# A change to a kernel

A Trainium2 kernel in Tile for eight cores. Each change is traced through the code before it is run; then its result is given, and at the end why.

## The inputs

From the reference program:

~~~python
kernel_name = 'mk_conv_seq_d2_conv_nhwc384_r2_1a9451'
~~~

The reference program's inputs, by name, type and shape, before any split over the cores:

~~~text
x: bfloat16 [8, 32, 32, 192]
L0_conv_w1: bfloat16 [32, 17, 8, 24, 24, 2]
L0_conv_b1: bfloat16 [32, 17, 8, 24, 2]
L0_conv_norm1_w: bfloat16 [192]
L0_conv_norm1_b: bfloat16 [192]
L0_conv_norm2_w: bfloat16 [192]
L0_conv_norm2_b: bfloat16 [192]
L0_conv_mlp_w1: bfloat16 [192, 768]
L0_conv_mlp_b1: bfloat16 [768]
L0_conv_mlp_w2: bfloat16 [768, 192]
L0_conv_mlp_b2: bfloat16 [192]
L1_conv_norm1_scale: bfloat16 [192]
L1_conv_norm1_bias: bfloat16 [192]
L1_conv_Wu: bfloat16 [192, 192]
L1_conv_bu: bfloat16 [192]
L1_conv_Wg: bfloat16 [192, 192]
L1_conv_bg: bfloat16 [192]
L1_conv_A: bfloat16 [192, 192]
L1_conv_norm2_scale: bfloat16 [192]
L1_conv_norm2_bias: bfloat16 [192]
L1_conv_mlp_w1: bfloat16 [192, 768]
L1_conv_mlp_b1: bfloat16 [768]
L1_conv_mlp_w2: bfloat16 [768, 192]
L1_conv_mlp_b2: bfloat16 [192]
~~~

## The kernel

This version passes the check below.

~~~python
import numpy as np
import ml_dtypes
from concourse import mybir, bass
from concourse.corewise_einops import SameChip
from concourse.libnrt import PhysicalAddress, get_dma_mask_from_physical, logical_to_physical_core_id
ACT = mybir.ActivationFunctionType
ALU = mybir.AluOpType
BF = mybir.dt.bfloat16
F32 = mybir.dt.float32
GROUPS = [list(range(8))]
def input_shard_spec():
    core = ("core_a", "core_b", "hbm")
    return {
        "x": (core, None, None, None),
        "L0_conv_w1": (core, None, None, None, None, None),
        "L0_conv_b1": (core, None, None, None, None),
    }
def _constants():
    sp = np.arange(1024)
    y, x = sp // 32, sp % 32
    hh, wf = np.meshgrid(np.arange(32), np.arange(17), indexing="ij")
    theta = 2 * np.pi * (hh[..., None] * y + wf[..., None] * x) / 32.0
    cos, sin = np.cos(theta), np.sin(theta)
    fwd = np.zeros((128, 4, 2, 8, 2, 2, 17))
    low = np.arange(512).reshape(128, 4)
    for par in range(2):
        for c, m in ((0, cos / 32), (1, -sin / 32)):
            for s in range(8):
                for hp in range(2):
                    h = 4 * s + 2 * hp + par
                    fwd[:, :, par, s, c, hp, :] = np.transpose(m[h][:, low], (1, 2, 0))
    fwd = fwd.reshape(128, 4, 2, 544)
    cw = np.zeros(640)
    cw[:544] = np.tile(np.where((np.arange(17) == 0) | (np.arange(17) == 16), 1.0, 2.0), 32)
    cw = np.ascontiguousarray(cw.reshape(5, 128).T).astype(np.float32)
    b = ml_dtypes.bfloat16
    return fwd.astype(b), cw, np.eye(128).astype(b)
def kernel(tc, ins, outs):
    nc = tc.nc
    out = outs[0]
    fwd_np, cw_np, id_np = _constants()
    fwd_d = nc.inline_tensor(fwd_np, "c_fwd")
    cw_d = nc.inline_tensor(cw_np, "c_cw")
    id_d = nc.inline_tensor(id_np, "c_id")
    w1d, b1d = ins["L0_conv_w1"], ins["L0_conv_b1"]
    import contextlib
    with contextlib.ExitStack() as st:
        cp = st.enter_context(tc.sbuf_pool(name="const", bufs=1))
        st_b = contextlib.ExitStack()
        bp_ = st_b.enter_context(tc.sbuf_pool(name="spec", bufs=1))
        ps = st_b.enter_context(tc.psum_pool(name="ps", bufs=6))
        def psum(name, shape=(128, 512), dtype=F32):
            return ps.tile(list(shape), dtype, name=name, tag="ps")
        def psum2(name, shape=(128, 512), dtype=F32):
            return ps.tile(list(shape), dtype, name=name, tag="ps2", bufs=2)
        rx = cp.tile([128, 2, 8, 3, 68], BF, name="rx")
        y1 = cp.tile([128, 2, 2, 8, 68], BF, name="y1")
        og = cp.tile([128, 8, 4, 384], BF, name="og")
        cc = st.enter_context(tc.collective(replica_groups=GROUPS, shared_outs=[rx[:], y1[:], og[:]], sems=10))
        sem = cc.sems
        def peers(arm):
            me = arm.logical % 8
            base = arm.logical - me
            for r in range(8):
                phys = logical_to_physical_core_id(base + r, arm.node_id_4)
                pa = PhysicalAddress.from_phys(phys, node_id=arm.node_id_4)
                yield r, pa, SameChip((phys ^ arm.pa.phys) & 7).queues
        def all_to_all(dst_of, src_of, s, acquire):
            for arm in tc.SwitchCoreId([mybir.EngineType.Pool], n=128):
                me = arm.logical % 8
                tr = [bass.RemoteDMATransfer(dma_engine_mask=q, src=src_of(r),
                                             dst=bass.Dst(dst_of(me), rid=pa.rid, pnc=pa.pnc, write_sem=s.sem))
                      for r, pa, q in peers(arm)]
                cc.remote_dma_fused(tr)
            cc.wait_inc(s, 16, acquire=acquire, expected_ns=2000)
        x_sb = cp.tile([128, 2, 4, 192], BF, name="x_sb")
        fwd = bp_.tile([128, 4, 2, 544], BF, name="fwd")
        cw = cp.tile([128, 5], F32, name="cw")
        rown = cp.tile([4, 128], BF, name="rown")
        ident = cp.tile([128, 128], BF, name="ident")
        zero = cp.tile([128, 512], BF, name="zero")
        eps5 = cp.tile([128, 1], F32, name="eps5")
        dummy = cp.tile([128, 1], F32, name="dummy")
        mhalf = cp.tile([128, 2], F32, name="mhalf")
        inv = cp.tile([128, 2, 5, 4, 128], BF, name="inv")
        rows = cp.tile([6, 192], BF, name="rows")
        brow = cp.tile([97, 1920], BF, name="brow")
        b2 = cp.tile([128, 2, 192], BF, name="b2")
        ma = cp.tile([128, 320], BF, name="ma")
        mb = cp.tile([128, 448], BF, name="mb")
        coln = cp.tile([128, 4], F32, name="coln")
        dcb = cp.tile([128, 2], F32, name="dcb")
        mv0 = cp.tile([128, 4, 2, 2], F32, name="mv0")
        s60 = cp.tile([128, 4, 2, 6], F32, name="s60")
        sd0 = cp.tile([128, 4, 2], F32, name="sd0")
        rs0 = cp.tile([128, 4, 2], F32, name="rs0")
        nm0 = cp.tile([128, 4, 2], F32, name="nm0")
        xs0 = bp_.tile([128, 2, 4, 192], BF, name="xs0")
        sd = bp_.tile([128, 2, 4, 8, 32], BF, name="sd")
        nbz = cp.tile([96, 3, 2, 97], BF, name="nbz")
        xTs = [cp.tile([97, 2, 256], BF, name=f"xT{q}") for q in range(4)]
        bdw = [bp_.tile([128, 68, 4, 32, 2], BF, name=f"bdw{h}") for h in range(2)]
        flat = [t[:].rearrange("p f j o c -> p (f j o c)").bitcast(F32) for t in bdw]
        NZ = 17 * 128
        def warm(n):
            for _ in range(n):
                wp = psum2("wp")
                nc.tensor.matmul(wp[:], lhsT=zero[:, 0:128], rhs=zero[:], start=True, stop=True)
        def clear(eng, h, lo, n):
            if eng is nc.scalar:
                eng.copy(flat[h][:, lo:lo + n], zero[:, 0:2].bitcast(F32).broadcast_to([128, n]))
            else:
                eng.memset(flat[h][:, lo:lo + n], 0.0)
        def load_w(h):
            for j in range(4):
                nc.sync.dma_start(out=bdw[h][32 * j:32 * j + 24, :, j, 0:24, :].rearrange("i f o c -> i f (o c)"),
                                  in_=w1d[:, :, 4 * h + j].rearrange("h w i o c -> i (h w) (o c)"))
                nc.sync.dma_start(out=bdw[h][32 * j + 24:32 * j + 25, :, j, 0:24, :].rearrange("i f o c -> i f (o c)"),
                                  in_=b1d[:, :, 4 * h + j].rearrange("h w o c -> (h w) (o c)").unsqueeze(0))
        def load96(name, n):
            w = cp.tile([96, 2, n], BF, name=f"r_{name}")
            nc.sync.dma_start(out=w[:], in_=ins[name].rearrange("(c p) n -> p c n", c=2))
            return w
        def load_w2(l):
            w2 = cp.tile([128, 6, 192], BF, name=f"w2{l}")
            nc.sync.dma_start(out=w2[:], in_=ins[f"L{l}_conv_mlp_w2"].rearrange("(p k) c -> p k c", p=128))
            return w2
        xin = ins["x"].rearrange("b (T yl) x c -> (b T) (yl x c)", T=2).rearrange("T (p r) -> p T r", p=128)
        ET = mybir.EngineType
        nc.gpsimd.memset(mhalf[:], -0.5)
        for q in range(2):
            clear(nc.gpsimd, 0, q * NZ, NZ)
        for q in range(3):
            clear(nc.gpsimd, 1, q * NZ, NZ)
        nc.gpsimd.memset(nbz[:], 0.0)
        for q in range(4):
            nc.gpsimd.memset(xTs[q][96:97, 0], 1.0)
        with tc.manual_schedule(engines={ET.DVE, ET.Activation, ET.SP}):
            nc.scalar.dma_start(out=x_sb[:, 1].rearrange("p t c -> p (t c)"), in_=xin[:, 1])
            nc.sync.dma_start(out=x_sb[:, 0].rearrange("p t c -> p (t c)"), in_=xin[:, 0])
            nc.scalar.dma_start(out=fwd[:, 2:4], in_=fwd_d[:, 2:4])
            nc.sync.dma_start(out=fwd[:, 0:2], in_=fwd_d[:, 0:2])
            nc.vector.memset(eps5[:], 1e-5)
            nc.vector.memset(zero[:], 0.0)
            nc.vector.memset(rown[:], 0.0)
            nc.vector.memset(rown[0:2].rearrange("r (j i) -> r j i", j=4)[:, :, 24:25], 1.0)
            for k, v in enumerate(("L0_conv_norm1_w", "L0_conv_norm1_b")):
                nc.sync.dma_start(out=rown[2 * k:2 * k + 2].rearrange("r (j i) -> r j i", j=4)[:, :, 0:24],
                                  in_=ins[v].rearrange("(h j i) -> h j i", h=2, j=4))
            nc.sync.dma_start(out=ident[:], in_=id_d[:])
            nc.sync.dma_start(out=cw[:], in_=cw_d[:])
            nc.scalar.activation(dummy[:], eps5[:], ACT.Sqrt)
            warm(18)
            nc.vector.memset(sd[:].rearrange("p a t b i -> p (a t b) i")[:, :, 24:32], 0.0)
            nc.vector.memset(sd[0:1, :, 0, :, 24:25], 32.0)
            clear(nc.vector, 0, 2 * NZ, NZ * 3 // 4)
            clear(nc.scalar, 0, 2 * NZ + NZ * 3 // 4, NZ // 4)
            for k in range(2):
                clear(nc.scalar, 0, 3 * NZ + k * NZ // 2, NZ // 2)
            load_w(0)
            def st0(tl):
                for T in range(2):
                    nc.vector.bn_stats(s60[:, tl, T], x_sb[:, T, tl])
                for T in range(2):
                    nc.vector.bn_aggr(mv0[:, tl, T], s60[:, tl, T])
            def rstd0(tls):
                nc.vector.reciprocal(rs0[:, tls], sd0[:, tls])
                nc.vector.scalar_tensor_tensor(out=nm0[:, tls], in0=mv0[:, tls, :, 0], scalar=-1.0, in1=rs0[:, tls],
                                               op0=ALU.mult, op1=ALU.mult)
            def apply0(tl):
                nc.scalar.activation(xs0[:, 1, tl], x_sb[:, 1, tl], ACT.Identity, scale=rs0[:, tl, 1:2], bias=nm0[:, tl, 1:2])
                nc.vector.tensor_scalar(out=xs0[:, 0, tl], in0=x_sb[:, 0, tl], scalar1=mv0[:, tl, 0, 0:1],
                                        scalar2=rs0[:, tl, 0:1], op0=ALU.subtract, op1=ALU.mult)
            def radix0(tl):
                for a, op in ((0, ALU.add), (1, ALU.subtract)):
                    nc.vector.tensor_tensor(out=sd[:, a, tl, :, 0:24],
                                            in0=xs0[:, 0, tl].rearrange("p (b i) -> p b i", b=8),
                                            in1=xs0[:, 1, tl].rearrange("p (b i) -> p b i", b=8), op=op)
            lo, hi = slice(0, 2), slice(2, 4)
            st0(0)
            st0(1)
            nc.scalar.activation(sd0[:, lo], mv0[:, lo, :, 1], ACT.Sqrt, bias=eps5[:])
            st0(2)
            rstd0(lo)
            apply0(0)
            apply0(1)
            radix0(0)
            st0(3)
            nc.scalar.activation(sd0[:, hi], mv0[:, hi, :, 1], ACT.Sqrt, bias=eps5[:])
            radix0(1)
            rstd0(hi)
            apply0(2)
            apply0(3)
            radix0(2)
            radix0(3)
            for k in range(4):
                clear(nc.scalar, 1, 3 * NZ + k * NZ // 4, NZ // 4)
            tpn = psum2("tpn", (128, 4), BF)
            nc.tensor.transpose(tpn[:], rown[:], ident[0:4, 0:4])
            nc.vector.tensor_copy(out=coln[:], in_=tpn[:])
            nc.vector.tensor_scalar(out=dcb[:], in0=coln[:, 2:4], scalar1=32.0, scalar2=None, op0=ALU.mult)
            for k, v in enumerate(("L0_conv_norm2_w", "L0_conv_norm2_b", "L1_conv_norm1_scale", "L1_conv_norm1_bias",
                                   "L1_conv_norm2_scale", "L1_conv_norm2_bias")):
                nc.sync.dma_start(out=rows[k:k + 1], in_=ins[v][:].unsqueeze(0))
            for l in range(2):
                nc.sync.dma_start(out=b2[:, l], in_=ins[f"L{l}_conv_mlp_b2"][:].unsqueeze(0).broadcast_to([128, 192]))
            load_w(1)
            o = 0
            boff = {}
            for v in ("L0_conv_mlp_b1", "L1_conv_bu", "L1_conv_bg", "L1_conv_mlp_b1"):
                n = ins[v].shape[0]
                nc.sync.dma_start(out=brow[96:97, o:o + n], in_=ins[v][:].unsqueeze(0))
                boff[v] = o
                o += n
            raw10 = load96("L0_conv_mlp_w1", 768)
            w20 = load_w2(0)
            rawg, rawu = load96("L1_conv_Wg", 192), load96("L1_conv_Wu", 192)
            A = ins["L1_conv_A"]
            nc.sync.dma_start(out=ma[:, 0:192], in_=A[0:128])
            nc.sync.dma_start(out=mb[0:64, 0:192], in_=A[128:192])
            nc.sync.dma_start(out=mb[64:128, 256:448], in_=A[128:192])
        tx = bp_.tile([128, 2, 8, 2, 4, 17], BF, name="tx")
        for h in range(2):
            for par in range(2):
                pf = [psum("pf") for _ in range(2)]
                for tl in range(4):
                    for c in range(2):
                        nc.tensor.matmul(pf[c][:, 0:272], lhsT=sd[:, par, tl, 4 * h:4 * h + 4, :].rearrange("p b i -> p (b i)"),
                                         rhs=fwd[:, tl, par].rearrange("p (s c f) -> p c s f", s=8, c=2)[:, c], start=(tl == 0), stop=(tl == 3))
                g = coln[:, h:h + 1]
                for c in range(2):
                    src = pf[c][:, 0:272].rearrange("p (s q w) -> p s q w", s=8, q=2)
                    dst = tx[:, h, :, c, par::2, :]
                    if c == 0:
                        nc.scalar.activation(dst, src, ACT.Copy, scale=g)
                    else:
                        nc.vector.tensor_scalar(out=dst, in0=src, scalar1=g, scalar2=None, op0=ALU.mult)
                    if c == 0 and par == 0:
                        nc.vector.tensor_scalar(out=tx[:, h, 0, 0, 0, 0:1], in0=pf[c][:, 0:1], scalar1=g,
                                                scalar2=dcb[:, h:h + 1], op0=ALU.mult, op1=ALU.add)
            all_to_all(lambda r: rx[:, h, r, 1:3].rearrange("p c f -> p (c f)"),
                       lambda r: tx[:, h, r].rearrange("p c q w -> p (c q w)"), sem[h], [rx[:, h]])
        ty = bp_.tile([128, 2, 2, 8, 2, 34], BF, name="ty")
        o1 = cp.tile([128, 2, 5, 2, 4, 24], BF, name="o1")
        cols = cp.tile([96, 2, 6], F32, name="cols")
        xb = cp.tile([128, 2, 4, 192], F32, name="xb")
        def neg(h):
            nc.vector.tensor_scalar(out=rx[:, h, :, 0, :], in0=rx[:, h, :, 2, :], scalar1=-1.0, scalar2=None, op0=ALU.mult)
        def mix(h, par):
            for hp in range(2):
                pm = psum("pm")
                pv = pm[:, 0:272].rearrange("p (w c b) -> p w c b", w=17, c=2)
                for w in range(17):
                    f = (2 * hp + par) * 17 + w
                    wt = bdw[h][:, f].rearrange("p j o c -> p (j o) c")
                    nc.tensor.matmul(pv[:, w], lhsT=wt[:, :, 0], rhs=rx[:, h, :, 1:3, f].rearrange("p b c -> p c b"),
                                     start=True, stop=False)
                    nc.tensor.matmul(pv[:, w], lhsT=wt[:, :, 1], rhs=rx[:, h, :, 0:2, f].rearrange("p b c -> p c b"),
                                     start=False, stop=True)
                src = pm[:, 0:272].rearrange("p (w c b) -> p b c w", w=17, c=2)
                dst = ty[:, h, par, :, :, 17 * hp:17 * hp + 17]
                if hp == 0:
                    nc.scalar.activation(dst, src, ACT.Relu)
                else:
                    nc.vector.tensor_scalar(out=dst, in0=src, scalar1=0.0, scalar2=None, op0=ALU.max)
            all_to_all(lambda r: y1[:, h, par, r], lambda r: ty[:, h, par, r].rearrange("p c f -> p (c f)"),
                       sem[2 + 2 * h + par], [y1[:, h, par]])
        def turn(h, par):
            tp = psum("tpo", (128, 5, 128), BF)
            for kt in range(5):
                n = 128 if kt < 4 else 32
                nc.tensor.transpose(tp[0:n, kt], y1[:, h, par].rearrange("p r f -> p (r f)")[:, 128 * kt:128 * kt + n], ident[:])
            for n, ks in ((128, slice(0, 4)), (32, slice(4, 5))):
                src = tp[0:n, ks].rearrange("p k (j o) -> p k j o", j=4)[:, :, :, 0:24]
                dst = o1[0:n, par, ks, h]
                if par == 0:
                    nc.vector.tensor_copy(out=dst, in_=src)
                else:
                    nc.scalar.copy(dst, src)
        class Fold:
            def __init__(self, raw, n, l, bias, spread=False):
                self.a = raw, n, l, bias, spread
                self.f = cp.tile([97, 2, 320 if spread else n], BF, name=f"f_{bias}")
            def scale(self):
                raw, n, l, bias, spread = self.a
                f = self.f
                src = [raw[:, c] if spread else raw[:, c].rearrange("i (p k) -> i k p", k=6) for c in range(2)]
                dst = [f[0:96, c, 0:n] if spread else f[0:96, c].rearrange("i (k p) -> i k p", k=6) for c in range(2)]
                nc.scalar.activation(dst[0], src[0], ACT.Copy, scale=cols[:, 0, 2 * l:2 * l + 1])
                nc.vector.tensor_scalar(out=dst[1], in0=src[1], scalar1=cols[:, 1, 2 * l:2 * l + 1], scalar2=None, op0=ALU.mult)
            def shift(self, psum):
                raw, n, l, bias, spread = self.a
                f = self.f
                step = min(n, 384)
                for o in range(0, n, step):
                    pb = psum("pb")
                    for c in range(2):
                        nc.tensor.matmul(pb[0:97, 0:step], lhsT=nbz[:, l, c], rhs=raw[:, c, o:o + step], start=(c == 0), stop=(c == 1))
                    dst, src = f[96:97, 0, o:o + step], pb[96:97, 0:step]
                    add = brow[96:97, boff[bias] + o:boff[bias] + o + step]
                    if not spread:
                        dst = f[96:97, 0].rearrange("i (k p) -> i k p", k=6)[:, :, o // 6:(o + step) // 6]
                        src, add = (v.rearrange("i (p k) -> i k p", k=6) for v in (src, add))
                    nc.vector.tensor_tensor(out=dst, in0=src, in1=add, op=ALU.add)
                if spread:
                    nc.gpsimd.memset(f[:, :, 192:256], 0.0)
                    nc.vector.tensor_copy(out=f[:, 0, 256:320], in_=f[:, 0, 128:192])
                    nc.vector.tensor_copy(out=f[0:96, 1, 256:320], in_=f[0:96, 1, 128:192])
        raw11 = cp.tile([96, 2, 768], BF, name="raw11")
        w21 = cp.tile([128, 6, 192], BF, name="w21")
        fold10 = Fold(raw10, 768, 0, "L0_conv_mlp_b1")
        foldg = Fold(rawg, 192, 1, "L1_conv_bg", True)
        foldu = Fold(rawu, 192, 1, "L1_conv_bu", True)
        fold11 = Fold(raw11, 768, 2, "L1_conv_mlp_b1")
        f10, fg, fu, f11 = fold10.f, foldg.f, foldu.f, fold11.f
        with tc.manual_schedule(engines={ET.PE, ET.DVE, ET.Activation}):
            for c in range(2):
                tpc = psum2("tpc", (96, 6), BF)
                nc.tensor.transpose(tpc[:], rows[:, 96 * c:96 * c + 96], ident[0:6, 0:6])
                nc.vector.tensor_copy(out=cols[:, c], in_=tpc[:])
                nc.vector.tensor_copy(out=nbz[:, :, c, 96], in_=tpc[:, 1::2])
            for par in range(2):
                for kt in range(5):
                    n = 128 if kt < 4 else 32
                    tp = psum("tpi", (128, 4, 128), BF)
                    for tl in range(4):
                        nc.tensor.transpose(tp[0:n, tl], fwd[:, tl, par, 128 * kt:128 * kt + n], ident[:])
                    if kt % 2 == 0:
                        nc.scalar.activation(inv[0:n, par, kt], tp[0:n], ACT.Copy, scale=cw[0:n, kt:kt + 1])
                    else:
                        nc.vector.tensor_scalar(out=inv[0:n, par, kt], in0=tp[0:n], scalar1=cw[0:n, kt:kt + 1], scalar2=None, op0=ALU.mult)
            neg(0)
            mix(0, 0)
            for T in range(2):
                nc.vector.tensor_tensor(out=xb[:, T], in0=x_sb[:, T], in1=b2[:, 0:1].broadcast_to([128, 4, 192]), op=ALU.add)
            mix(0, 1)
            neg(1)
            mix(1, 0)
            turn(0, 0)
            fold10.scale()
            mix(1, 1)
            nc.vector.memset(raw11[0:1, 0, 0:2], 0.0)
            nc.vector.memset(w21[0:1, 0, 0:2], 0.0)
            turn(0, 1)
            fold10.shift(psum2)
            turn(1, 0)
            warm(2)
            turn(1, 1)
        nc.sync.dma_start(out=raw11[:], in_=ins["L1_conv_mlp_w1"].rearrange("(c p) n -> p c n", c=2))
        nc.sync.dma_start(out=w21[:], in_=ins["L1_conv_mlp_w2"].rearrange("(p k) c -> p k c", p=128))
        st_b.close()
        wk = st.enter_context(tc.sbuf_pool(name="work", bufs=1))
        pq = st.enter_context(tc.psum_pool(name="pq", bufs=2))
        def work(name, q, shape, dtype=BF, bufs=1):
            return wk.tile(shape, dtype, name=name, tag=f"{name}{q}", bufs=bufs)
        nc.vector.memset(ma[:, 192:256], 0.0)
        nc.vector.memset(mb[0:64, 192:448], 0.0)
        nc.vector.memset(mb[64:128, 0:192], 0.0)
        nc.vector.tensor_copy(out=ma[:, 256:320], in_=ma[:, 128:192])
        nc.vector.tensor_copy(out=mb[64:128, 192:256], in_=mb[64:128, 384:448])
        def psq(name, q, shape=(128, 512), dtype=F32):
            return pq.tile(list(shape), dtype, name=name, tag=f"ps{q}")
        def norm_T(q, src, eps):
            mv = work("mv", q, [128, 2, 2], F32)
            for t in range(2):
                s6 = work("s6", q, [128, 6], F32, bufs=2)
                nc.vector.bn_stats(s6[:], src[:, t])
                nc.vector.bn_aggr(mv[:, t], s6[:])
            ve = work("ve", q, [128, 2], F32)
            nc.vector.tensor_scalar(out=ve[:], in0=mv[:, :, 1], scalar1=eps, scalar2=None, op0=ALU.add)
            rs = work("rs", q, [128, 2], F32)
            nc.gpsimd.tensor_tensor(out=rs[:], in0=ve[:], in1=mhalf[:], op=ALU.pow)
            xh = work("xh", q, [128, 2, 192], BF)
            nm = work("nm", q, [128, 1], F32)
            nc.vector.scalar_tensor_tensor(out=nm[:], in0=mv[:, 1, 0:1], scalar=-1.0, in1=rs[:, 1:2], op0=ALU.mult, op1=ALU.mult)
            nc.scalar.activation(xh[:, 1], src[:, 1], ACT.Identity, scale=rs[:, 1:2], bias=nm[:])
            nc.vector.tensor_scalar(out=xh[:, 0], in0=src[:, 0], scalar1=mv[:, 0, 0:1], scalar2=rs[:, 0:1],
                                    op0=ALU.subtract, op1=ALU.mult)
            tp = psq("tpx", q, (96, 2, 256), BF)
            for t in range(2):
                for c in range(2):
                    nc.tensor.transpose(tp[:, c, 128 * t:128 * t + 128], xh[:, t, 96 * c:96 * c + 96], ident[:])
            nc.scalar.copy(xTs[q][0:96], tp[:])
            return xTs[q]
        def mlp(q, xT, f, w2, func):
            hid = work("hid", q, [128, 6, 256], BF, bufs=2)
            for kk in range(3):
                ph = psq("ph", q)
                for k in (2 * kk, 2 * kk + 1):
                    ks = slice(128 * k, 128 * k + 128)
                    d = ph[:, 256 * (k % 2):256 * (k % 2) + 256]
                    nc.tensor.matmul(d, lhsT=f[0:97, 0, ks], rhs=xT[0:97, 0], start=True, stop=False)
                    nc.tensor.matmul(d, lhsT=f[0:96, 1, ks], rhs=xT[0:96, 1], start=False, stop=True)
                nc.scalar.activation(hid[:, 2 * kk:2 * kk + 2].rearrange("p k n -> p (k n)"), ph[:], func)
            po = psq("po", q)
            for t in range(2):
                for k in range(6):
                    nc.tensor.matmul(po[:, 192 * t:192 * t + 192], lhsT=hid[:, k, 128 * t:128 * t + 128], rhs=w2[:, k],
                                     start=(k == 0), stop=(k == 5))
            return po[:, 0:384].rearrange("p (t c) -> p t c", t=2)
        def proj(q, f, xT):
            dst = psq("pj", q)
            for c, n in ((0, 97), (1, 96)):
                nc.tensor.matmul(dst[:, 0:256], lhsT=f[0:n, c, 0:128], rhs=xT[0:n, c], start=(c == 0), stop=(c == 1))
            for i, (t, c, n) in enumerate(((0, 0, 97), (0, 1, 96), (1, 0, 97), (1, 1, 96))):
                nc.tensor.matmul(dst[:, 256:384], lhsT=f[0:n, c, 128 + 64 * t:256 + 64 * t], rhs=xT[0:n, c, 128 * t:128 * t + 128],
                                 start=(i == 0), stop=(i == 3))
            return dst[:, 0:384]
        def mat_a(q, src):
            dst = psq("pa", q)
            nc.tensor.matmul(dst[:, 0:256], lhsT=ma[:, 0:128], rhs=src[:, 0:256], start=True, stop=False)
            nc.tensor.matmul(dst[:, 0:128], lhsT=mb[:, 0:128], rhs=src[:, 256:384], start=False, stop=False)
            nc.tensor.matmul(dst[:, 128:256], lhsT=mb[:, 256:384], rhs=src[:, 256:384], start=False, stop=True)
            nc.tensor.matmul(dst[:, 256:384], lhsT=mb[:, 128:256], rhs=src[:, 256:384], start=True, stop=False)
            nc.tensor.matmul(dst[:, 256:384], lhsT=ma[:, 128:256], rhs=src[:, 0:128], start=False, stop=False)
            nc.tensor.matmul(dst[:, 256:384], lhsT=ma[:, 192:320], rhs=src[:, 128:256], start=False, stop=True)
            return dst[:, 0:384]
        xs = [work("xs", q, [128, 2, 192], F32) for q in range(4)]
        x1 = [work("x1", q, [128, 2, 192], F32) for q in range(4)]
        hs, x2, xr2, xT2 = [None] * 4, [None] * 4, [None] * 4, [None] * 4
        for pair in range(2):
            for t in range(2):
                q = 2 * pair + t
                pe = psq("pe", q)
                for par in range(2):
                    for kt in range(5):
                        n = 128 if kt < 4 else 32
                        nc.tensor.matmul(pe[:, 192 * par:192 * par + 192], lhsT=inv[0:n, par, kt, 2 * pair + t],
                                         rhs=o1[0:n, par, kt].rearrange("p h j o -> p (h j o)"), start=(kt == 0), stop=(kt == 4))
                ev = work("ev", q, [128, 192], F32)
                nc.scalar.copy(ev[:], pe[:, 0:192])
                for T, op in ((0, ALU.add), (1, ALU.subtract)):
                    nc.vector.tensor_tensor(out=xs[2 * pair + T][:, t], in0=ev[:], in1=pe[:, 192:384], op=op)
        def chain(q):
            pair, T = q // 2, q % 2
            xT = norm_T(q, xs[q], 1e-5)
            xr = work("xr", q, [128, 2, 192], F32)
            nc.gpsimd.tensor_tensor(out=xr[:], in0=xs[q][:], in1=xb[:, T, 2 * pair:2 * pair + 2], op=ALU.add)
            yield
            po = mlp(q, xT, f10, w20, ACT.Gelu)
            nc.vector.tensor_tensor(out=x1[q][:], in0=po, in1=xr[:], op=ALU.add)
            yield
            xT = norm_T(q, x1[q], 1e-6)
            yield
            pg = proj(q, fg, xT)
            pu = proj(q, fu, xT)
            th = work("th", q, [128, 384])
            nc.scalar.activation(th[:], pg, ACT.Tanh, scale=0.5)
            u = work("u", q, [128, 384])
            nc.scalar.copy(u[:], pu)
            gt = work("gt", q, [128, 384])
            nc.vector.tensor_scalar(out=gt[:], in0=th[:], scalar1=0.5, scalar2=0.5, op0=ALU.mult, op1=ALU.add)
            gu = work("gu", q, [128, 384])
            nc.vector.tensor_tensor(out=gu[:], in0=gt[:], in1=u[:], op=ALU.mult)
            v = work("v", q, [128, 384])
            nc.vector.tensor_tensor(out=v[:], in0=u[:], in1=gu[:], op=ALU.subtract)
            h = v
            yield
            for step in range(7):
                pa = mat_a(q, h)
                he = work("he", q, [128, 384])
                nc.scalar.copy(he[:], pa)
                hm = work("hm", q, [128, 384])
                nc.vector.tensor_tensor(out=hm[:], in0=he[:], in1=gt[:], op=ALU.mult)
                h = work("h", q, [128, 384], BF, bufs=2)
                eng = nc.gpsimd if (q + step) % 3 == 0 else nc.vector
                eng.tensor_tensor(out=h[:], in0=hm[:], in1=v[:], op=ALU.add)
                yield
            tp = psq("tph", q, (128, 2, 192), BF)
            for t in range(2):
                nc.tensor.transpose(tp[:, t, 0:128], h[:, 128 * t:128 * t + 128], ident[:])
            nc.tensor.transpose(tp[:, :, 128:192], h[:, 256:384], ident[:])
            x2 = work("x2", q, [128, 2, 192], F32)
            nc.vector.tensor_tensor(out=x2[:], in0=tp[:], in1=x1[q][:], op=ALU.add)
            xT = norm_T(q, x2, 1e-6)
            xr2 = work("xr2", q, [128, 2, 192], F32)
            nc.gpsimd.tensor_tensor(out=xr2[:], in0=x2[:], in1=b2[:, 1:2].broadcast_to([128, 2, 192]), op=ALU.add)
            yield
            po = mlp(q, xT, f11, w21, ACT.Gelu_apprx_tanh)
            ot = work("ot", q, [128, 2, 192])
            nc.vector.tensor_tensor(out=ot[:], in0=po, in1=xr2[:], op=ALU.add)
            send(q, ot)
            yield
        ov = out.rearrange("b y x c -> b (y x) c").rearrange("b (T p q t) c -> b p q T (t c)", T=2, p=128, q=2)
        def send(q, ot):
            s = sem[6 + q]
            otf = ot[:].rearrange("p t c -> p (t c)")
            for arm in tc.SwitchCoreId([mybir.EngineType.Pool, mybir.EngineType.SP], n=128):
                me = arm.logical % 8
                if me != 0:
                    _, pa, _ = next(peers(arm))
                    mask = get_dma_mask_from_physical(arm.pa.phys, pa.phys)
                    cc.remote_dma_fused([bass.RemoteDMATransfer(
                        dma_engine_mask=mask, src=otf, dst=bass.Dst(og[:, me, q], rid=pa.rid, pnc=pa.pnc, write_sem=s.sem))])
                else:
                    tot = 0
                    for r, pa, _ in peers(arm):
                        if r:
                            tot += bin(get_dma_mask_from_physical(pa.phys, arm.pa.phys)).count("1")
                    nc.sync.dma_start(out=ov[0, :, q // 2, q % 2], in_=otf)
                    cc.wait_inc(s, tot, acquire=[og[:, :, q]])
                    for r in range(1, 8):
                        nc.sync.dma_start(out=ov[r, :, q // 2, q % 2], in_=og[:, r, q])
        chains = [chain(q) for q in range(4)]
        for stage in range(13):
            if stage in (2, 6):
                for k, f in enumerate((foldg, foldu) if stage == 2 else (fold11,)):
                    f.scale()
                    f.shift(lambda n: psq(n, k))
            for c in chains:
                next(c)
~~~

## The check

Each version is built for the chip and then run in the instruction-level simulator with its race detector on. The run must end, and the outputs must be finite and agree with the reference within bounds. A version can fail by a data race, a semaphore race, a deadlock, NaN or inf, wrong values, a read of memory that it has not written, or a refusal by the build. The simulator fills memory that was never written with NaN and refuses most reads of bytes that still belong to an earlier tile. Tile gives a tile its slot at its first write; tiles of one tag take their slots in the order in which the code first writes them, while other ready work may be reordered; a deadlock over slots is found when the kernel is built. The race detector takes semaphore waits and drains, with what follows from them, as order. Queue order serves between TensorE's matmuls and transposes, except in the row-tile case below; on another engine it does not order a compute instruction's write after an earlier compute instruction's read, whatever the distance. It also counts as data races, when nothing orders them, two engines on one PSUM bank and 32-partition quadrant, reads included; two matmuls from different row tiles of one tiling mode into one bank and quadrant; and two Pool instructions in which different Q7 cores both read or both write the same 16 partitions, the cores being counted from each operand's start partition. A wait on an engine's compute instruction covers its earlier compute instructions. Most reads of SBUF or PSUM bytes last written under another tensor's name are refused, padding included.

## Change 1, to the kernel above

~~~diff
--- before.py
+++ after.py
@@ -48,11 +48,11 @@
         cp = st.enter_context(tc.sbuf_pool(name="const", bufs=1))
         st_b = contextlib.ExitStack()
         bp_ = st_b.enter_context(tc.sbuf_pool(name="spec", bufs=1))
-        ps = st_b.enter_context(tc.psum_pool(name="ps", bufs=6))
+        ps = st_b.enter_context(tc.psum_pool(name="ps", bufs=8))
         def psum(name, shape=(128, 512), dtype=F32):
             return ps.tile(list(shape), dtype, name=name, tag="ps")
         def psum2(name, shape=(128, 512), dtype=F32):
-            return ps.tile(list(shape), dtype, name=name, tag="ps2", bufs=2)
+            return ps.tile(list(shape), dtype, name=name, tag="ps")
         rx = cp.tile([128, 2, 8, 3, 68], BF, name="rx")
         y1 = cp.tile([128, 2, 2, 8, 68], BF, name="y1")
         og = cp.tile([128, 8, 4, 384], BF, name="og")
@@ -96,6 +96,7 @@
         rs0 = cp.tile([128, 4, 2], F32, name="rs0")
         nm0 = cp.tile([128, 4, 2], F32, name="nm0")
         xs0 = bp_.tile([128, 2, 4, 192], BF, name="xs0")
+        tx = bp_.tile([128, 2, 8, 2, 4, 17], BF, name="tx")
         sd = bp_.tile([128, 2, 4, 8, 32], BF, name="sd")
         nbz = cp.tile([96, 3, 2, 97], BF, name="nbz")
         xTs = [cp.tile([97, 2, 256], BF, name=f"xT{q}") for q in range(4)]
@@ -132,10 +133,11 @@
             clear(nc.gpsimd, 0, q * NZ, NZ)
         for q in range(3):
             clear(nc.gpsimd, 1, q * NZ, NZ)
+        clear(nc.gpsimd, 1, 3 * NZ, NZ // 2)
         nc.gpsimd.memset(nbz[:], 0.0)
         for q in range(4):
             nc.gpsimd.memset(xTs[q][96:97, 0], 1.0)
-        with tc.manual_schedule(engines={ET.DVE, ET.Activation, ET.SP}):
+        with tc.manual_schedule(engines={ET.DVE, ET.Activation, ET.SP, ET.PE}):
             nc.scalar.dma_start(out=x_sb[:, 1].rearrange("p t c -> p (t c)"), in_=xin[:, 1])
             nc.sync.dma_start(out=x_sb[:, 0].rearrange("p t c -> p (t c)"), in_=xin[:, 0])
             nc.scalar.dma_start(out=fwd[:, 2:4], in_=fwd_d[:, 2:4])
@@ -193,18 +195,38 @@
             apply0(3)
             radix0(2)
             radix0(3)
-            for k in range(4):
-                clear(nc.scalar, 1, 3 * NZ + k * NZ // 4, NZ // 4)
             tpn = psum2("tpn", (128, 4), BF)
             nc.tensor.transpose(tpn[:], rown[:], ident[0:4, 0:4])
             nc.vector.tensor_copy(out=coln[:], in_=tpn[:])
             nc.vector.tensor_scalar(out=dcb[:], in0=coln[:, 2:4], scalar1=32.0, scalar2=None, op0=ALU.mult)
+            for k in range(2):
+                clear(nc.scalar, 1, 3 * NZ + NZ // 2 + k * NZ // 4, NZ // 4)
+            pf = {}
+            for tl in range(4):
+                for h in range(2):
+                    for par in range(2):
+                        for c in range(2):
+                            if tl == 0:
+                                pf[h, par, c] = psum("pf")
+                            nc.tensor.matmul(pf[h, par, c][:, 0:272], lhsT=sd[:, par, tl, 4 * h:4 * h + 4, :].rearrange("p b i -> p (b i)"),
+                                             rhs=fwd[:, tl, par].rearrange("p (s c f) -> p c s f", s=8, c=2)[:, c], start=(tl == 0), stop=(tl == 3))
+            for h in range(2):
+                g = coln[:, h:h + 1]
+                for par in range(2):
+                    for c in range(2):
+                        src = pf[h, par, c][:, 0:272].rearrange("p (s q w) -> p s q w", s=8, q=2)
+                        dst = tx[:, h, :, c, par::2, :]
+                        if c == 0:
+                            nc.scalar.activation(dst, src, ACT.Copy, scale=g)
+                        else:
+                            nc.vector.tensor_scalar(out=dst, in0=src, scalar1=g, scalar2=None, op0=ALU.mult)
+                nc.scalar.activation(tx[:, h, 0, 0, 0, 0:1], pf[h, 0, 0][:, 0:1], ACT.Identity, scale=g, bias=dcb[:, h:h + 1])
+            load_w(1)
             for k, v in enumerate(("L0_conv_norm2_w", "L0_conv_norm2_b", "L1_conv_norm1_scale", "L1_conv_norm1_bias",
                                    "L1_conv_norm2_scale", "L1_conv_norm2_bias")):
                 nc.sync.dma_start(out=rows[k:k + 1], in_=ins[v][:].unsqueeze(0))
             for l in range(2):
                 nc.sync.dma_start(out=b2[:, l], in_=ins[f"L{l}_conv_mlp_b2"][:].unsqueeze(0).broadcast_to([128, 192]))
-            load_w(1)
             o = 0
             boff = {}
             for v in ("L0_conv_mlp_b1", "L1_conv_bu", "L1_conv_bg", "L1_conv_mlp_b1"):
@@ -219,25 +241,7 @@
             nc.sync.dma_start(out=ma[:, 0:192], in_=A[0:128])
             nc.sync.dma_start(out=mb[0:64, 0:192], in_=A[128:192])
             nc.sync.dma_start(out=mb[64:128, 256:448], in_=A[128:192])
-        tx = bp_.tile([128, 2, 8, 2, 4, 17], BF, name="tx")
         for h in range(2):
-            for par in range(2):
-                pf = [psum("pf") for _ in range(2)]
-                for tl in range(4):
-                    for c in range(2):
-                        nc.tensor.matmul(pf[c][:, 0:272], lhsT=sd[:, par, tl, 4 * h:4 * h + 4, :].rearrange("p b i -> p (b i)"),
-                                         rhs=fwd[:, tl, par].rearrange("p (s c f) -> p c s f", s=8, c=2)[:, c], start=(tl == 0), stop=(tl == 3))
-                g = coln[:, h:h + 1]
-                for c in range(2):
-                    src = pf[c][:, 0:272].rearrange("p (s q w) -> p s q w", s=8, q=2)
-                    dst = tx[:, h, :, c, par::2, :]
-                    if c == 0:
-                        nc.scalar.activation(dst, src, ACT.Copy, scale=g)
-                    else:
-                        nc.vector.tensor_scalar(out=dst, in0=src, scalar1=g, scalar2=None, op0=ALU.mult)
-                    if c == 0 and par == 0:
-                        nc.vector.tensor_scalar(out=tx[:, h, 0, 0, 0, 0:1], in0=pf[c][:, 0:1], scalar1=g,
-                                                scalar2=dcb[:, h:h + 1], op0=ALU.mult, op1=ALU.add)
             all_to_all(lambda r: rx[:, h, r, 1:3].rearrange("p c f -> p (c f)"),
                        lambda r: tx[:, h, r].rearrange("p c q w -> p (c q w)"), sem[h], [rx[:, h]])
         ty = bp_.tile([128, 2, 2, 8, 2, 34], BF, name="ty")
@@ -314,11 +318,6 @@
         fold11 = Fold(raw11, 768, 2, "L1_conv_mlp_b1")
         f10, fg, fu, f11 = fold10.f, foldg.f, foldu.f, fold11.f
         with tc.manual_schedule(engines={ET.PE, ET.DVE, ET.Activation}):
-            for c in range(2):
-                tpc = psum2("tpc", (96, 6), BF)
-                nc.tensor.transpose(tpc[:], rows[:, 96 * c:96 * c + 96], ident[0:6, 0:6])
-                nc.vector.tensor_copy(out=cols[:, c], in_=tpc[:])
-                nc.vector.tensor_copy(out=nbz[:, :, c, 96], in_=tpc[:, 1::2])
             for par in range(2):
                 for kt in range(5):
                     n = 128 if kt < 4 else 32
@@ -331,20 +330,27 @@
                         nc.vector.tensor_scalar(out=inv[0:n, par, kt], in0=tp[0:n], scalar1=cw[0:n, kt:kt + 1], scalar2=None, op0=ALU.mult)
             neg(0)
             mix(0, 0)
-            for T in range(2):
-                nc.vector.tensor_tensor(out=xb[:, T], in0=x_sb[:, T], in1=b2[:, 0:1].broadcast_to([128, 4, 192]), op=ALU.add)
             mix(0, 1)
             neg(1)
             mix(1, 0)
+            for c in range(2):
+                tpc = psum2("tpc", (96, 6), BF)
+                nc.tensor.transpose(tpc[:], rows[:, 96 * c:96 * c + 96], ident[0:6, 0:6])
+                nc.vector.tensor_copy(out=cols[:, c], in_=tpc[:])
+                nc.vector.tensor_copy(out=nbz[:, :, c, 96], in_=tpc[:, 1::2])
             turn(0, 0)
+            for T in range(2):
+                nc.vector.tensor_tensor(out=xb[:, T], in0=x_sb[:, T], in1=b2[:, 0:1].broadcast_to([128, 4, 192]), op=ALU.add)
             fold10.scale()
             mix(1, 1)
             nc.vector.memset(raw11[0:1, 0, 0:2], 0.0)
             nc.vector.memset(w21[0:1, 0, 0:2], 0.0)
             turn(0, 1)
+            warm(1)
             fold10.shift(psum2)
+            warm(1)
             turn(1, 0)
-            warm(2)
+            warm(1)
             turn(1, 1)
         nc.sync.dma_start(out=raw11[:], in_=ins["L1_conv_mlp_w1"].rearrange("(c p) n -> p c n", c=2))
         nc.sync.dma_start(out=w21[:], in_=ins["L1_conv_mlp_w2"].rearrange("(p k) c -> p k c", p=128))
~~~

### Trace

1. The hunks, in order.
   - `ps` goes from `bufs=6` plus tag `ps2` with `bufs=2` to one tag `ps` with `bufs=8`.
   - `tx` is created earlier, in the same pool.
   - Pool takes over the clear of `flat[1]` from 3*NZ for NZ//2 words.
   - PE joins the first `manual_schedule`.
   - ACT's four clears of `flat[1]` become two, placed after `dcb`.
   - The forward DFT matmuls and evacuations move into the first block, with `tl` outermost and eight open `pf` tiles. The DC term moves from DVE to an ACT `Identity`.
   - `load_w(1)` moves ahead of the `rows` and `b2` loads.
   - The `tpc` block moves after `mix(1, 0)`, and `xb` moves after `turn(0, 0)`.
   - `warm` calls are spread out.

2. PSUM space. The old total was 6 + 2 = 8 banks. The new total is 8 slots of at most 2 KiB: `[128,512]` F32 is 2048 bytes, `tpo` is 5*128*2 = 1280 bytes and `tpi` is 1024 bytes. That is 8 banks, the whole PSUM by the Trainium skill's PSUM page. `pq` opens only after `st_b.close()` and takes 4 tags times 2 = 8 banks. It fits.

3. Can eight open `pf` tiles deadlock over slots? In round-robin order, the 18 `wp` tiles use slots 0..7, 0..7, 0, 1. `tpn` then takes slot 2. The `pf` tiles take 3, 4, 5, 6, 7, 0, 1, 2.
   - The first seven follow `wp` tiles, which have no reader and are released by their own matmul.
   - The eighth, `pf[1,1,1]`, needs `tpn` released. Its reader is `nc.vector.tensor_copy(out=coln[:], in_=tpn[:])`, which stands before every `pf` instruction on DVE and depends only on the transpose.
   - No evacuation is needed before all eight are open, because tl=1..3 reuse the dictionary's tiles.

   With eight slots all eight coexist, so no cycle forms here.

4. Later tiles of the tag. The first `tpi` needs a `pf` evacuated. Those evacuations stand in the first block on ACT and DVE, ahead of the second block's work. In the second block each `tpi`, `pm`, `tpc`, `tpo` and `pb` is read right after it is written, in the code order that PE, DVE and ACT are held to. `wp` has no reader. At no point does a ninth tile have to open before an older one's reader is issued.

5. Accumulation flags. Trip tl=0 gives `start=True` once in each of eight different banks, trips 1 and 2 add, and trip 3 has `stop=True`. The PSUM page says a first matmul clears written bits over its bank and quadrants. With one group per bank, interleaving clears no other group's bits. Each output is 272 columns, and only 0:272 is read.

6. Row tiles. `tpn` contracts over 4 rows and `tpc` over 6, both from partition 0, while the others start at partition 0 too. There are no two different row tiles of one mode. A reused bank is also released only after its last accessor, so the mixing of `wp`, `tpc` and `pb` in one tag adds no bank conflict.

7. Evacuation. For each h, ACT reads c=0 tiles and DVE reads c=1 tiles, which are separate banks, so the two engines need not meet in a bank. The old code had DVE and ACT both reading the par=0, c=0 bank; that pair is gone. Writes go to `tx[:, h, :, c, par::2, :]`, so q=0,2 come from par 0 and q=1,3 from par 1, as before.

8. Is the DC value right? The final `activation(..., ACT.Identity, scale=g, bias=dcb[:, h:h + 1])` gives g*pf + dcb, by the ScalarE page's `func(scale * in + bias)`. The old DVE op gave mult by `g`, then add `dcb`. The target `tx[:, h, 0, 0, 0, 0:1]` was first written by the Copy for par=0, c=0. The Identity follows it on the same ACT queue, and that queue is strict FIFO by the same skill. Tile also tracks the write after write. `dcb` is F32 `[128,2]`, written by DVE earlier, and Tile waits on it. The value is unchanged.

9. Zero coverage of `bdw[1]`. NZ = 17*128 = 2176, and the flat size is 68*4*32*2*2/4 = 8704 = 4*NZ words.
   - Pool writes 0..6528 in three clears, then 6528..7616.
   - ACT trips k=0 and k=1 write 7616..8160 and 8160..8704.

   No gap and no overlap.

10. Does the earlier `load_w(1)` overtake a clear or lock SP? It writes `bdw[1]` partitions after all these clears in program order, so Tile makes it wait on Pool and ACT. Pool's memsets depend on nothing. ACT's two clears need `zero` and earlier ACT work, whose inputs (`x_sb`, the DVE statistics) do not need later SP loads. The ACT evacuations behind them need `coln`, from `rown` and `ident`, and both are loaded on SP before `load_w(0)`. `fwd` is loaded at the head of the block. So SP stalls for a time but no cycle closes.

11. Moved exchange. `all_to_all` for h=0 and h=1 keeps `sem[0]`, `sem[1]`, the 16 count and the `acquire` slices. `dst_of` and `src_of` are called inside the same trip, so the loop variable is right. `tx` is complete by program order, and the dependency covers each slice it reads. Remote writes land in `rx[:, h, r, 1:3]`, while `neg` writes index 0 after the wait.

12. Moved `tpc`. The first readers of `cols` are `fold10.scale()`, after `turn(0, 0)`. The first reader of `nbz` is `fold10.shift`, later still. Both writes now come after `mix(1, 0)` and before these. `rows` is loaded in the first block. `mix` and `neg` read neither `cols` nor `nbz`. Is the zeroing of `nbz` still ahead? The Pool memset stands at the top, and the column-96 copy waits on it.

13. Moved `xb` reads `x_sb` and `b2`, both loaded earlier. Its first reader is `chain`, far later. The extra `warm(1)` calls read `zero`, written in full by DVE. `raw11` and `w21` keep their memsets ahead of the DMAs.

14. SBUF. `tx` has the same shape and pool, created earlier under its own name and written in full: h, c and both parities cover all s, q and w. Growth is nil.

15. The riskiest new access is the eighth `pf` matmul into the slot that `tpn` held. The DVE copy into `coln`, ahead of it in order, closes it. Next is the ACT Identity over an ACT-written element, closed by Tile's dependency. No step found a fault, so the version is expected to pass.

Verdict before the run: it passes the check (chance of passing: 88 in 100).

### Result

The version passed the check.

## Why change 1 passed

A near version deadlocked:

~~~text
concourse.bass_interp.DeadlockException: Deadlock detected!
Tile pf_276 (needed by I-277, InstMatmult from kernel.py::211) is waiting for a slot of tag 'ps' of pool 'ps' (bufs=7); all of that tag's slots are held by pf_262, pf_264, pf_266, pf_268, pf_270, pf_272, pf_274.
If the tiles on a line above must be live at the same time, raise bufs= for their tag or give some of them another tag.
Core 0, ins I-278, InstMatmult from kernel.py::211 deadlocked waiting for instruction I-277, InstMatmult from kernel.py::211 to start in instruction I-278
[cut]
~~~

From that version to this one:

~~~diff
--- before.py
+++ after.py
@@ -49,9 +49,9 @@
         st_b = contextlib.ExitStack()
         bp_ = st_b.enter_context(tc.sbuf_pool(name="spec", bufs=1))
-        ps = st_b.enter_context(tc.psum_pool(name="ps", bufs=7))
+        ps = st_b.enter_context(tc.psum_pool(name="ps", bufs=8))
         def psum(name, shape=(128, 512), dtype=F32):
             return ps.tile(list(shape), dtype, name=name, tag="ps")
         def psum2(name, shape=(128, 512), dtype=F32):
-            return ps.tile(list(shape), dtype, name=name, tag="ps2", bufs=1)
+            return ps.tile(list(shape), dtype, name=name, tag="ps")
         rx = cp.tile([128, 2, 8, 3, 68], BF, name="rx")
         y1 = cp.tile([128, 2, 2, 8, 68], BF, name="y1")
~~~

The place that could most easily have broken is the set of eight `pf` tiles. With `tl` outermost, `if tl == 0:` with `pf[h, par, c] = psum("pf")` opens one tile for each of 2 x 2 x 2 combinations. No group ends before `stop=(tl == 3)`, and the evacuations come after the whole loop nest. All eight must therefore be live together, and PE issues in code order, since `ET.PE` joins the block.

The line that keeps it right is `tc.psum_pool(name="ps", bufs=8)`, with `psum2` on the same tag `"ps"`. The eight slots are eight banks, all of PSUM by the Trainium skill's PSUM page. The other users of the tag do not hold a slot across the nest: each `wp` has no reader, and `tpn` is read by the `coln` copy, which depends on no `pf`.

The near version kept a separate one-slot tag `ps2` and left `ps` with seven. Its message says that `pf_276` waits for a slot of tag `ps` (bufs=7), held by the seven tiles `pf_262` to `pf_274`: the eighth tile against the seven before it. None of the seven could be released, because their later `tl` matmuls stand behind the blocked one. The rule, that live tiles may not outnumber a tag's slots, comes from the code and the message.

On a chip. No chip run of this version is shown, and a pass in the simulator leaves that open.

The trace in hindsight. The forecast was right. Step 3 decided it: eight `pf` tiles against eight slots, with the eighth needing only that `tpn` be released, and that needing no evacuation. Step 3's round-robin slot numbers are an assumption about the allocator, but the conclusion does not need them, since every `wp` and `tpn` is released whichever slot it takes. Step 4's later reuse of the tag, step 8's DC term and step 10's SP order are settled for this run by the pass. The near version's message confirms that seven slots for this loop order deadlock, which step 3 implies by its count without testing seven.

To carry over. When a loop is reordered so that accumulation groups stay open together, count the tiles live before the first evacuation and compare with `bufs` of their own tag; slots kept under another tag do not help.
